# A change to a kernel

A Trainium2 kernel in Tile for eight cores. Each change is traced through the code before it is run; then its result is given, and at the end why.

## The inputs

From the reference program:

~~~python
kernel_name = 'mk_prb_d1_jaxref_r4_f7141c'
~~~

The reference program's inputs, by name, type and shape, before any split over the cores:

~~~text
L0_attn_input_tensor: bfloat16 [8, 512, 256]
L0_attn_ln_gamma: bfloat16 [256]
L0_attn_ln_beta: bfloat16 [256]
L0_attn_W_in: bfloat16 [256, 1160]
L0_attn_b_in: bfloat16 [1160]
L0_attn_A_log: bfloat16 [8]
L0_attn_D_skip: bfloat16 [8]
L0_attn_dt_bias: bfloat16 [8]
L0_attn_W_out: bfloat16 [512, 256]
L0_attn_b_out: bfloat16 [256]
L0_ffn_Wq: bfloat16 [256, 256]
L0_ffn_bq: bfloat16 [256]
L0_ffn_Wk: bfloat16 [256, 256]
L0_ffn_bk: bfloat16 [256]
L0_ffn_Wv: bfloat16 [256, 256]
L0_ffn_bv: bfloat16 [256]
L0_ffn_Wo: bfloat16 [256, 256]
L0_ffn_bo: bfloat16 [256]
L0_ffn_router_w: bfloat16 [256, 1]
L0_ffn_router_b: bfloat16 [1]
L0_ffn_W1: bfloat16 [4, 256, 1024]
L0_ffn_b1: bfloat16 [4, 1024]
L0_ffn_W2: bfloat16 [4, 1024, 256]
L0_ffn_b2: bfloat16 [4, 256]
L0_ffn_ln1_g: bfloat16 [256]
L0_ffn_ln1_b: bfloat16 [256]
L0_ffn_ln2_g: bfloat16 [256]
L0_ffn_ln2_b: bfloat16 [256]
~~~

## The kernel

This version passes the check below. Parts that the changes do not touch are left out, as marked.

~~~python
from concourse import bass, mybir
from concourse.bass import MemoryType
from concourse.libnrt import PhysicalAddress, physical_to_logical_core_id
from concourse.replica_groups import get_dma_mask_from_physical
BF = mybir.dt.bfloat16
F32 = mybir.dt.float32
F16 = mybir.dt.float16
I32 = mybir.dt.int32
ACT = mybir.ActivationFunctionType
OP = mybir.AluOpType
AX = mybir.AxisListType
EPS = 1e-5
def input_shard_spec():
    return {"L0_attn_input_tensor": (("core_a", "core_b", "hbm"), None, None)}
def bc(ap, dim, n):
    s = list(ap.shape)
    return ap.unsqueeze(dim).broadcast_to(s[:dim] + [n] + s[dim:])
def to_rank0(arm):
    rank = arm.logical % 8
    chip = arm.pa.phys - arm.pa.phys % 8
    (dst,) = [c for c in range(chip, chip + 8) if physical_to_logical_core_id(c, arm.node_id_4) == arm.logical - rank]
    pa = PhysicalAddress.from_phys(dst, node_id=arm.node_id_4)
    return rank, pa, (0xFFFF if rank == 0 else get_dma_mask_from_physical(arm.pa.phys, dst))
def kernel(tc, ins, outs):
    nc = tc.nc
    V, S, T, G = nc.vector, nc.scalar, nc.tensor, nc.gpsimd
    A = {k[8:]: v for k, v in ins.items() if k.startswith("L0_attn_")}
    F = {k[7:]: v for k, v in ins.items() if k.startswith("L0_ffn_")}
    x_in = A["input_tensor"]
    pid = nc.partition_id(engines=[mybir.EngineType.SP, mybir.EngineType.Pool])
    import contextlib
    es = contextlib.ExitStack()
# ... lines 33 to 38 stand in the diff
        def ct(shape, dt, name):
            return cst.tile(shape, dt, name=name, tag=name)
        def at(shape, dt, name):
            return pha.tile(shape, dt, name=name, tag=name)
        x_sb = ct([128, 4, 256], BF, "x_sb")
        def load_w(name, src, eng, kd, n):
            t = (at if name in ("win", "wq", "wkk", "wv", "wout") else ct)([128, kd, n], BF, name)
            eng.dma_start(out=t[:], in_=src.rearrange("(k p) n -> p k n", p=128))
            return t
        vr = ct([16, 128], BF, "vr")
        def row(r, src, n):
            nc.sync.dma_start(out=vr[r:r + n, :], in_=src.rearrange("(r c) -> r c", c=128))
        def bcast(name, src, n):
            t = ct([128, n], BF, name)
            nc.sync.dma_start(out=t[:], in_=bc(src, 0, 128))
            return t
        for tb in range(4):
            (nc.sync if tb % 2 == 0 else nc.scalar).dma_start(out=x_sb[:, tb, :], in_=x_in[0, tb * 128:(tb + 1) * 128, :])
        wq = load_w("wq", F["Wq"][:, :], nc.scalar, 2, 256)
        wkk = load_w("wkk", F["Wk"][:, :], nc.scalar, 2, 256)
        row(0, A["ln_gamma"][:], 2)
        row(2, A["ln_beta"][:], 2)
        row(6, F["bq"][:], 2)
        row(8, F["bk"][:], 2)
        row(10, F["bv"][:], 2)
        win = at([128, 2, 1160], BF, "win")
        nc.sync.dma_start(out=win[:, :, 1024:1160], in_=A["W_in"][:, 1024:1160].rearrange("(k p) n -> p k n", p=128))
        row(4, A["b_in"][1024:1152], 1)
# ... lines 67 to 86 left out
        b1l_b = bcast("b1l_b", F["ln1_b"][:], 256)
# ... lines 88 to 91 left out
        b2r = ct([128, 1024], BF, "b2r")
        V.memset(b2r[:], 0.0)
        nc.sync.dma_start(out=b2r[0:1, :], in_=F["b2"].rearrange("e n -> (e n)").unsqueeze(0))
        w1 = ct([128, 4, 2, 1024], BF, "w1")
        w2 = ct([128, 4, 8, 256], BF, "w2")
        for e in range(4):
            nc.sync.dma_start(out=w1[:, e], in_=F["W1"][e].rearrange("(k p) n -> p k n", p=128))
            nc.sync.dma_start(out=w2[:, e], in_=F["W2"][e].rearrange("(k p) n -> p k n", p=128))
        S.preload_act_table_set("natural_log_exp_and_others")
        one_bf = ct([128, 128], BF, "one_bf")
        V.memset(one_bf[:], 1.0)
        warm = ct([128, 512], BF, "warm")
        V.memset(warm[:], 1.0)
        one_h = ct([128, 128], F16, "one_h")
        V.memset(one_h[:], 1.0)
        ident = ct([128, 128], BF, "ident")
        G.affine_select(out=ident[:], in_=one_bf[:], pattern=[[-1, 128]], compare_op=OP.is_equal, fill=0.0, base=0, channel_multiplier=1)
        row0 = ct([128, 128], BF, "row0")
        G.affine_select(out=row0[:], in_=one_bf[:], pattern=[[0, 128]], compare_op=OP.is_ge, fill=0.0, base=0, channel_multiplier=-1)
        row1 = ct([128, 128], BF, "row1")
        G.affine_select(out=row1[:], in_=one_bf[:], pattern=[[0, 128]], compare_op=OP.is_ge, fill=0.0, base=1, channel_multiplier=-1)
        tri_bf = ct([128, 128], BF, "tri_bf")
        G.affine_select(out=tri_bf[:], in_=one_bf[:], pattern=[[1, 128]], compare_op=OP.is_ge, fill=0.0, base=0, channel_multiplier=-1)
        tri_h = ct([128, 128], F16, "tri_h")
        G.affine_select(out=tri_h[:], in_=one_h[:], pattern=[[1, 128]], compare_op=OP.is_ge, fill=0.0, base=0, channel_multiplier=-1)
        u_h = ct([128, 128], F16, "u_h")
        G.affine_select(out=u_h[:], in_=one_h[:], pattern=[[-1, 128]], compare_op=OP.is_gt, fill=0.0, base=0, channel_multiplier=1)
        hm = ct([128, 8], F32, "hm")
# ... lines 120 to 125 stand in the diff
            st = ct([128, n, 6], F32, name + "st")
            mv = ct([128, n, 2], F32, name + "mv")
            for i in range(n):
                V.bn_stats(out=st[:, i, :], in_=src(i))
            for i in range(n):
                V.bn_aggr(out=mv[:, i, :], in_=st[:, i, :])
            return mv
        psA = es_a.enter_context(tc.tile_pool(name="psA", bufs=3, space=MemoryType.PSUM))
        psS = es_a.enter_context(tc.tile_pool(name="psS", bufs=2, space=MemoryType.PSUM))
        psO = es_a.enter_context(tc.tile_pool(name="psO", bufs=1, space=MemoryType.PSUM))
        def pA(dt=F32, n=512):
            return psA.tile([128, n], dt, name="pA", tag="pA")
        wm = psS.tile([128, 4, 256], F32, name="sc", tag="sc")
        for i in range(14):
            T.matmul(wm[:, 0:2, :], lhsT=one_bf[:], rhs=warm[:], start=True, stop=True)
        mv = ln_stats(lambda i: x_sb[:, i, :], "x", 4)
        rs = ct([128, 8], F32, "rs")
        ve = ct([128, 8], F32, "ve")
        V.tensor_scalar(out=ve[:, 0:4], in0=mv[:, :, 1], scalar1=EPS, scalar2=None, op0=OP.add)
        V.scalar_tensor_tensor(out=ve[:, 4:8], in0=ve[:, 0:4], scalar=EPS, in1=mv[:, :, 1], op0=OP.mult, op1=OP.add)
        S.activation(out=ve[:], in_=ve[:], func=ACT.Ln)
        S.activation(out=rs[:], in_=ve[:], func=ACT.Exp, scale=-0.5)
        xn = ct([128, 4, 256], F32, "xn")
        xnb = at([128, 4, 256], BF, "xnb")
        nmb = at([128, 4, 256], BF, "nmb")
        for i in range(4):
            V.tensor_scalar(out=xnb[:, i, :], in0=x_sb[:, i, :], scalar1=mv[:, i, 0:1], scalar2=rs[:, i:i + 1], op0=OP.subtract, op1=OP.mult)
        xT = at([128, 2, 512], BF, "xT")
        uT = at([128, 2, 512], BF, "uT")
        for kd in range(2):
            pt = pA(BF, 1024)
            for tb in range(4):
                T.transpose(pt[:, tb * 128:(tb + 1) * 128], xnb[:, tb, kd * 128:(kd + 1) * 128], ident[:])
            S.copy(out=xT[:, kd, :], in_=pt[:, 0:512])
        vc = ct([128, 16], F32, "vc")
        pt = pA(BF, 1024)
        T.transpose(pt[:, 0:12], vr[0:12, :], ident[0:12, 0:12])
        V.tensor_copy(out=vc[:, 0:12], in_=pt[:, 0:12])
        b1c = ct([128, 32], F32, "b1c")
        def do_b1c():
            pt = pA(BF, 1024)
            T.transpose(pt[:, 0:32], vr2[:], ident[0:32, 0:32])
            V.tensor_copy(out=b1c[:], in_=pt[:, 0:32])
# ... lines 169 to 176 stand in the diff
            p = pA()
# ... lines 178 to 191 stand in the diff
                T.matmul(p[:, 0:256], lhsT=xT[:, kd, kb * 128:(kb + 1) * 128], rhs=wv[:, kd, :], start=(kd == 0), stop=(kd == 1))
            S.copy(out=vaug[:, kb, :, 0:16], in_=p[:, 0:256].rearrange("p (h d) -> p h d", d=16))
        do_q(0)
        do_k(0)
        wmb = psO.tile([128, 2, 8, 17], F32, name="o", tag="o")
# ... lines 197 to 204 stand in the diff
            do_v(kb)
        for kd in range(2):
            pt = pA(BF, 1024)
            for tb in range(4):
                T.transpose(pt[:, tb * 128:(tb + 1) * 128], nmb[:, tb, kd * 128:(kd + 1) * 128], ident[:])
            S.activation(out=uT[:, kd, :], in_=pt[:, 0:512], func=ACT.Identity, scale=vc[:, kd:kd + 1], bias=vc[:, 2 + kd:3 + kd])
        btm = at([128, 4, 128], BF, "btm")
        G.memset(btm[:], 0.0)
        dtp = ct([128, 4, 8], F32, "dtp")
        dbias = ct([128, 8], F32, "dbias")
        V.tensor_tensor(out=dbias[:], in0=binc_b[:, 128:136], in1=dtb_b[:], op=OP.add)
        for tb in range(4):
            p = pA()
            for kd in range(2):
                T.matmul(p[:, 0:136], lhsT=uT[:, kd, tb * 128:(tb + 1) * 128], rhs=win[:, kd, 1024:1160], start=(kd == 0), stop=(kd == 1))
            V.tensor_tensor(out=dtp[:, tb, :], in0=p[:, 128:136], in1=dbias[:], op=OP.add)
            V.tensor_tensor(out=btm[:, tb, 0:64], in0=p[:, 0:64], in1=binc_b[:, 0:64], op=OP.add)
        aneg = ct([128, 8], F32, "aneg")
        S.activation(out=aneg[:], in_=alog_b[:], func=ACT.Exp)
        dab = ct([128, 32], F32, "dab")
        dtv = ct([128, 4, 8], F32, "dtv")
        dtf = dtp[:].rearrange("p a b -> p (a b)")
        V.scalar_tensor_tensor(out=dab[:], in0=dtf, scalar=-1.0, in1=dtf, op0=OP.mult, op1=OP.min)
        S.activation(out=dab[:], in_=dab[:], func=ACT.Exp)
        S.activation(out=dab[:], in_=dab[:], func=ACT.Ln, bias=1.0)
        V.scalar_tensor_tensor(out=dtv[:].rearrange("p a b -> p (a b)"), in0=dtf, scalar=0.0, in1=dab[:], op0=OP.max, op1=OP.add)
        dta = ct([128, 4, 8], F16, "dta")
        dtt = ct([128, 4, 8], F32, "dtt")
        V.tensor_tensor(out=dtt[:], in0=dtv[:], in1=bc(aneg[:], 1, 4), op=OP.mult)
        V.tensor_scalar(out=dta[:], in0=dtt[:], scalar1=-1.0, scalar2=-60000.0, op0=OP.mult, op1=OP.max)
        pd = pA()
        dflat = dta[:].rearrange("p a b -> p (a b)")
        T.matmul(pd[:, 0:32], lhsT=tri_h[:], rhs=dflat, start=True, stop=True)
        T.matmul(pd[:, 32:64], lhsT=u_h[:], rhs=dflat, start=True, stop=True)
        T.matmul(pd[:, 64:96], lhsT=one_h[:], rhs=dflat, start=True, stop=True)
        dec = ct([128, 3, 4, 8], F32, "dec")
        S.activation(out=dec[:].rearrange("p a b c -> p (a b c)"), in_=pd[:, 0:96], func=ACT.Exp)
        attn = ct([128, 4, 256], BF, "attn")
        aT = ct([128, 2, 512], BF, "aT")
        x1 = ct([128, 4, 256], F32, "x1")
        x1T = ct([128, 2, 512], BF, "x1T")
        keys = ct([128, 4], F32, "keys")
        msk = ct([128, 4, 4], F32, "msk")
        l1 = ct([128, 4, 2], F32, "l1")
        rs1 = ct([128, 4], F32, "rs1")
        def ln1_a(tb, ps):
            pt = ps(BF, 1024)
            for kd in range(2):
                T.transpose(pt[:, kd * 128:(kd + 1) * 128], attn[:, tb, kd * 128:(kd + 1) * 128], ident[:])
            for kd in range(2):
                V.tensor_scalar(out=aT[:, kd, tb * 128:(tb + 1) * 128], in0=pt[:, kd * 128:(kd + 1) * 128], scalar1=vc[:, 10 + kd:11 + kd], scalar2=None, op0=OP.add)
            p = ps()
            T.matmul(p[:, 0:256], lhsT=row0[:], rhs=brow[:, 512:768], start=True, stop=False)
            for kd in range(2):
                T.matmul(p[:, 0:256], lhsT=aT[:, kd, tb * 128:(tb + 1) * 128], rhs=wo[:, kd, :], start=False, stop=(kd == 1))
            V.tensor_tensor(out=x1[:, tb, :], in0=p[:, 0:256], in1=xn[:, tb, :], op=OP.add)
            st = sm.tile([128, 6], F32, name="st", tag="st")
            V.bn_stats(out=st[:], in_=x1[:, tb, :])
            V.bn_aggr(out=l1[:, tb, :], in_=st[:])
        def rstd(dst, mvs, n):
            v2 = sm.tile([128, 4], F32, name="v2", tag="v2")
            V.tensor_scalar(out=v2[:, 0:n], in0=mvs, scalar1=EPS, scalar2=None, op0=OP.add)
            G.tensor_tensor(out=dst, in0=v2[:, 0:n], in1=nhalf[:, 0:n], op=OP.pow)
        def ln1_b(tb, ps, x1b_on_act):
            V.scalar_tensor_tensor(out=x1[:, tb, :], in0=x1[:, tb, :], scalar=l1[:, tb, 0:1], in1=g1_b[:], op0=OP.subtract, op1=OP.mult)
            V.scalar_tensor_tensor(out=x1[:, tb, :], in0=x1[:, tb, :], scalar=rs1[:, tb:tb + 1], in1=b1l_b[:], op0=OP.mult, op1=OP.add)
            x1b = sm.tile([128, 256], BF, name="x1b", tag="x1b")
            if x1b_on_act:
                S.copy(out=x1b[:], in_=x1[:, tb, :])
            else:
                G.tensor_copy(out=x1b[:], in_=x1[:, tb, :])
            pt = ps(BF, 1024)
            for kd in range(2):
                T.transpose(pt[:, kd * 128:(kd + 1) * 128], x1b[:, kd * 128:(kd + 1) * 128], ident[:])
            dst = x1T[:, :, tb * 128:(tb + 1) * 128]
            src = pt[:, 0:256].rearrange("p (k t) -> p k t", k=2)
            if x1b_on_act:
                S.copy(out=dst, in_=src)
            else:
                V.tensor_copy(out=dst, in_=src)
            kj = sm.tile([128, 256], F32, name="kj", tag="kj")
            V.scalar_tensor_tensor(out=kj[:], in0=x1[:, tb, :], scalar=1.0, in1=rw_b[:], op0=OP.mult, op1=OP.mult, accum_out=keys[:, tb:tb + 1])
        def router(half):
            hs = slice(half * 2, half * 2 + 2)
            kk = sm.tile([128, 2], F32, name="kk", tag="kk")
            V.tensor_scalar(out=kk[:], in0=keys[:, hs], scalar1=rb_b[:, 0:1], scalar2=None, op0=OP.add)
            ki = sm.tile([128, 2], I32, name="ki", tag="ki")
            kf = sm.tile([128, 2], F32, name="kf", tag="kf")
            gt = sm.tile([128, 2], F32, name="gt", tag="gt")
            V.tensor_copy(out=ki[:], in_=kk[:])
            V.tensor_copy(out=kf[:], in_=ki[:])
            V.tensor_tensor(out=gt[:], in0=kf[:], in1=kk[:], op=OP.is_gt)
            V.tensor_tensor(out=ki[:], in0=kf[:], in1=gt[:], op=OP.subtract)
            V.tensor_scalar(out=ki[:], in0=ki[:], scalar1=3, scalar2=None, op0=OP.bitwise_and)
            V.tensor_copy(out=kf[:], in_=ki[:])
            for e in range(4):
                V.tensor_scalar(out=msk[:, e, hs], in0=kf[:], scalar1=float(e), scalar2=None, op0=OP.is_equal)
        fill = []
        wcb = at([128, 2, 128], BF, "wcb")
        G.tensor_copy(out=wcb[:, :, 0:64], in_=win[:, :, 1088:1152])
        G.tensor_copy(out=wcb[:, :, 64:128], in_=win[:, :, 1024:1088])
        bT = at([128, 512], BF, "bT")
        cT = at([128, 512], BF, "cT")
        G.memset(bT[64:128, :], 0.0)
        def do_bc():
            p = pA()
            for kd in range(2):
                T.matmul(p[:], lhsT=win[:, kd, 1024:1152], rhs=uT[:, kd, :], start=(kd == 0), stop=(kd == 1))
            V.tensor_scalar(out=bT[0:64, :], in0=p[0:64, :], scalar1=vc[0:64, 4:5], scalar2=None, op0=OP.add)
            p = pA()
            for kd in range(2):
                T.matmul(p[:], lhsT=wcb[:, kd, :], rhs=uT[:, kd, :], start=(kd == 0), stop=(kd == 1))
            V.tensor_scalar(out=cT[:], in0=p[:], scalar1=vc[:, 5:6], scalar2=None, op0=OP.add)
        xs = at([128, 4, 512], BF, "xs")
        sz = at([128, 4, 512], BF, "sz")
        dtx = at([128, 4, 512], BF, "dtx")
        dtxe = at([128, 4, 512], BF, "dtxe")
        xd = at([128, 4, 512], BF, "xd")
# ... lines 323 to 325 left out
        def do_xs(tb):
            if tb == 0:
                V.tensor_tensor(out=ded[:], in0=dec[:, 1], in1=dtv[:], op=OP.mult)
            p = pA()
            for kd in range(2):
                T.matmul(p[:], lhsT=uT[:, kd, tb * 128:(tb + 1) * 128], rhs=win[:, kd, 512:1024], start=(kd == 0), stop=(kd == 1))
            V.tensor_tensor(out=xs[:, tb, :], in0=p[:], in1=bin_b[:], op=OP.add)
            G.tensor_tensor(out=hv(dtx[:, tb, :]), in0=hv(xs[:, tb, :]), in1=bc(dtv[:, tb, :], 2, 64), op=OP.mult)
            G.tensor_tensor(out=hv(dtxe[:, tb, :]), in0=hv(xs[:, tb, :]), in1=bc(ded[:, tb, :], 2, 64), op=OP.mult)
            G.tensor_tensor(out=hv(xd[:, tb, :]), in0=hv(xs[:, tb, :]), in1=bc(dsk_b[:], 2, 64), op=OP.mult)
        def do_z(tb):
            p = pA()
            T.matmul(p[:], lhsT=row0[:], rhs=brow[:, 0:512], start=True, stop=False)
            for kd in range(2):
                T.matmul(p[:], lhsT=uT[:, kd, tb * 128:(tb + 1) * 128], rhs=win[:, kd, 0:512], start=False, stop=(kd == 1))
            th = wk.tile([128, 512], BF, name="th", tag="th")
            S.activation(out=th[:], in_=p[:], func=ACT.Tanh, scale=0.5)
            V.scalar_tensor_tensor(out=sz[:, tb, :], in0=th[:], scalar=1.0, in1=p[:], op0=OP.add, op1=OP.mult)
        yT = at([128, 4, 512], BF, "yT")
        ss = {"bf": None, "f": None}
        drs = {}
        def do_dr(c):
            drs[c] = wk.tile([128, 8, 128], F16, name="dr", tag="dr")
            G.tensor_tensor(out=drs[c][:], in0=bc(tri_h[:], 1, 8), in1=bc(dta[:, c, :], 2, 128), op=OP.mult)
# ... lines 350 to 353 left out
        def do_gm(c):
            cs = slice(c * 128, (c + 1) * 128)
            pg = pA()
            T.matmul(pg[:, 0:128], lhsT=bT[:, cs], rhs=cT[:, cs], start=True, stop=True)
            gms[c] = wk.tile([128, 128], BF, name="gm", tag="gm")
            V.tensor_tensor(out=gms[c][:], in0=pg[:, 0:128], in1=tri_bf[:], op=OP.mult)
        def do_L(c, hh):
# ... lines 361 to 364 left out
            pl = pA()
            T.matmul(pl[:], lhsT=u_h[:], rhs=drs[c][:, hh * 4:hh * 4 + 4, :].rearrange("p a b -> p (a b)"), start=True, stop=True)
            S.activation(out=L[:, hh * 4:hh * 4 + 4, :].rearrange("p a b -> p (a b)"), in_=pl[:], func=ACT.Exp)
            V.tensor_tensor(out=M[:, hh * 4:hh * 4 + 4, :], in0=L[:, hh * 4:hh * 4 + 4, :], in1=bc(gms[c][:], 1, 4), op=OP.mult)
        def do_y(c):
            py = pA()
            for h in range(8):
                T.matmul(py[:, h * 64:(h + 1) * 64], lhsT=Ms[c][:, h, :], rhs=dtx[:, c, h * 64:(h + 1) * 64], start=True, stop=True)
            ys[c] = wk.tile([128, 512], BF, name="y", tag="y")
            V.tensor_tensor(out=ys[c][:], in0=py[:], in1=xd[:, c, :], op=OP.add)
        def do_inter(c):
            y = ys[c]
            if c > 0:
                pi = pA()
                T.matmul(pi[:], lhsT=cT[:, c * 128:(c + 1) * 128], rhs=ss["bf"][:], start=True, stop=True)
                yi = wk.tile([128, 512], BF, name="yi", tag="yi")
                V.tensor_tensor(out=hv(yi[:]), in0=hv(pi[:]), in1=bc(dec[:, 0, c, :], 2, 64), op=OP.mult)
                V.tensor_tensor(out=y[:], in0=y[:], in1=yi[:], op=OP.add)
            V.tensor_tensor(out=y[:], in0=y[:], in1=sz[:, c, :], op=OP.mult)
        def do_yT(c):
            pt = pA(BF, 1024)
            for j in range(4):
                T.transpose(pt[:, j * 128:(j + 1) * 128], ys[c][:, j * 128:(j + 1) * 128], ident[:])
            V.tensor_scalar(out=yT[:, :, c * 128:(c + 1) * 128], in0=pt[:, 0:512].rearrange("p (j t) -> p j t", j=4), scalar1=0.5, scalar2=None, op0=OP.mult)
        def do_state(c):
            ps = pA()
            T.matmul(ps[:], lhsT=btm[:, c, :], rhs=dtxe[:, c, :], start=True, stop=True)
            nf = wk.tile([128, 512], F32, name="st_f", tag="st_f")
            nb = wk.tile([128, 512], BF, name="st_bf", tag="st_bf")
            if ss["f"] is None:
                V.tensor_copy(out=nf[:], in_=ps[:])
            else:
                tmp = wk.tile([128, 512], F32, name="sttmp", tag="sttmp")
                G.tensor_tensor(out=hv(tmp[:]), in0=hv(ss["f"][:]), in1=bc(dec[:, 2, c, :], 2, 64), op=OP.mult)
                V.tensor_tensor(out=nf[:], in0=tmp[:], in1=ps[:], op=OP.add)
            G.tensor_copy(out=nb[:], in_=nf[:])
            ss["f"], ss["bf"] = nf, nb
        base = ct([128, 4, 256], F32, "base")
        xx = at([128, 4, 256], F32, "xx")
        def do_xn(i):
            G.tensor_scalar(out=xn[:, i, :], in0=x_sb[:, i, :], scalar1=mv[:, i, 0:1], scalar2=rs[:, i:i + 1], op0=OP.subtract, op1=OP.mult)
        def do_xx(i):
            G.tensor_tensor(out=xx[:, i, :], in0=x_sb[:, i, :], in1=xn[:, i, :], op=OP.add)
        def do_base(tb):
            p = pA()
            T.matmul(p[:, 0:256], lhsT=row1[:], rhs=brow[:, 768:1024], start=True, stop=False)
            for j in range(4):
                T.matmul(p[:, 0:256], lhsT=yT[:, j, tb * 128:(tb + 1) * 128], rhs=wout[:, j, :], start=False, stop=(j == 3))
            V.tensor_tensor(out=base[:, tb, :], in0=p[:, 0:256], in1=xx[:, tb, :], op=OP.add)
        f = fill.append
        f(lambda: (do_q(1), do_k(1), do_dr(0)))
        f(lambda: do_bc())
        def chunk_steps(c):
            return [
                lambda: do_xs(c),
                lambda: do_gm(c),
                lambda: (do_z(c), do_xn(c)),
                lambda: do_L(c, 0),
                lambda: (do_L(c, 1), do_dr(c + 1) if c < 3 else None),
                lambda: do_y(c),
                lambda: do_inter(c),
                lambda: (do_yT(c), do_xx(c)),
# ... lines 427 to 555 stand in the diff
            st = sm.tile([128, 6], F32, name="st", tag="st")
            V.bn_stats(out=st[:], in_=x1[:, tb, :])
            V.bn_aggr(out=l2[:, tb, :], in_=st[:])
            rstd(rs2[:, tb:tb + 1], l2[:, tb, 1:2], 1)
            V.scalar_tensor_tensor(out=x1[:, tb, :], in0=x1[:, tb, :], scalar=l2[:, tb, 0:1], in1=g2_b[:], op0=OP.subtract, op1=OP.mult)
            V.scalar_tensor_tensor(out=mine[:, tb, :], in0=x1[:, tb, :], scalar=rs2[:, tb:tb + 1], in1=base[:, tb, :], op0=OP.mult, op1=OP.add)
            for arm in tc.SwitchCoreId([mybir.EngineType.Pool]):
                rank, pa, mask = to_rank0(arm)
                cc.remote_dma(every[:, tb, rank, :], mine[:, tb, :], remote_sem=cc.sems[tb], pid=pa.pnc, routing_id=pa.rid, dma_engine_mask=mask)
# ... lines 565 to 582 stand in the diff
~~~

## The check

Each version is built for the chip and then run in the instruction-level simulator with its race detector on. The run must end, and the outputs must be finite and agree with the reference within bounds. A version can fail by a data race, a semaphore race, a deadlock, NaN or inf, wrong values, a read of memory that it has not written, or a refusal by the build. The simulator fills memory that was never written with NaN and refuses most reads of bytes that still belong to an earlier tile. Tile gives a tile its slot at its first write; tiles of one tag take their slots in the order in which the code first writes them, while other ready work may be reordered; a deadlock over slots is found when the kernel is built.

## Change 1, to the kernel above

~~~diff
--- before.py
+++ after.py
@@ -33,6 +33,7 @@
     with es:
         cst = es.enter_context(tc.tile_pool(name="cst", bufs=1))
         sm = es.enter_context(tc.tile_pool(name="sm", bufs=2))
+        hp = es.enter_context(tc.tile_pool(name="hp", bufs=2))
         es_a = contextlib.ExitStack()
         pha = es_a.enter_context(tc.tile_pool(name="pha", bufs=1))
         wk = es_a.enter_context(tc.tile_pool(name="wk", bufs=2))
@@ -120,6 +121,8 @@
         V.memset(hm[:], 1.0)
         G.affine_select(out=hm[:], in_=hm[:], pattern=[[-16, 8]], compare_op=OP.is_ge, fill=0.0, base=0, channel_multiplier=1)
         G.affine_select(out=hm[:], in_=hm[:], pattern=[[16, 8]], compare_op=OP.is_ge, fill=0.0, base=15, channel_multiplier=-1)
+        hmx = ct([128, 2], F32, "hmx")
+        V.tensor_reduce(out=hmx[:], in_=hm[:].rearrange("p (i j) -> p j i", j=2), axis=AX.X, op=OP.add)
         nhalf = ct([128, 8], F32, "nhalf")
         V.memset(nhalf[:], -0.5)
         def ln_stats(src, name, n):
@@ -169,8 +172,10 @@
         bq4 = ct([128, 2], F32, "bq4")
         V.tensor_scalar(out=bq4[:], in0=vc[:, 6:8], scalar1=0.25, scalar2=None, op0=OP.mult)
         qT = at([128, 2, 512], BF, "qT")
-        kT = at([128, 2, 512], BF, "kT")
-        kz = at([128, 16, 512], BF, "kz")
+        kz = at([128, 2, 2, 512], BF, "kz")
+        bkm = ct([128, 2, 2], F32, "bkm")
+        for j in range(2):
+            V.tensor_scalar(out=bkm[:, j, :], in0=vc[:, 8:10], scalar1=hmx[:, j:j + 1], scalar2=None, op0=OP.mult)
         vaug = at([128, 4, 16, 17], BF, "vaug")
         G.memset(vaug[:], 1.0)
         def proj_fm(w, m):
@@ -178,14 +183,13 @@
             for kd in range(2):
                 T.matmul(p[:], lhsT=w[:, kd, m * 128:(m + 1) * 128], rhs=xT[:, kd, :], start=(kd == 0), stop=(kd == 1))
             return p
-        def do_kz(h):
-            V.tensor_scalar(out=kz[:, h, :], in0=kT[:, h // 8, :], scalar1=hm[:, h % 8:h % 8 + 1], scalar2=None, op0=OP.mult)
         def do_q(m):
             p = proj_fm(wq, m)
             S.activation(out=qT[:, m, :], in_=p[:], func=ACT.Identity, bias=bq4[:, m:m + 1], scale=0.25)
         def do_k(m):
             p = proj_fm(wkk, m)
-            V.tensor_scalar(out=kT[:, m, :], in0=p[:], scalar1=vc[:, 8 + m:9 + m], scalar2=None, op0=OP.add)
+            for j in range(2):
+                V.tensor_scalar(out=kz[:, j, m, :], in0=p[:], scalar1=hmx[:, j:j + 1], scalar2=bkm[:, j, m:m + 1], op0=OP.mult, op1=OP.add)
         def do_v(kb):
             p = pA()
             for kd in range(2):
@@ -197,8 +201,6 @@
         wmf = wmb[:].rearrange("p a b c -> p (a b c)")
         for i in range(16):
             T.matmul(wmf[:, 0:256], lhsT=one_bf[:], rhs=warm[:, 0:256], start=True, stop=True)
-        for h in range(3):
-            do_kz(h)
         for i in range(4):
             V.tensor_scalar(out=nmb[:, i, :], in0=x_sb[:, i, :], scalar1=mv[:, i, 0:1], scalar2=rs[:, 4 + i:5 + i], op0=OP.subtract, op1=OP.mult)
         for kb in range(4):
@@ -427,129 +429,201 @@
             ] + ([lambda: do_state(c)] if c < 3 else []) + [lambda: do_base(c)]
         for c in range(4):
             fill += chunk_steps(c)
-        late = [
-            lambda: ln1_a(0, pA),
-            lambda: (ln1_a(1, pA), rstd(rs1[:, 0:2], l1[:, 0:2, 1], 2)),
-            lambda: ln1_b(0, pA, False),
-            lambda: ln1_b(1, pA, False),
-            lambda: (router(0), do_b1c()),
-        ]
-        pos = 30
-        for k, st in enumerate(late):
-            fill.insert(pos + 2 * k, st)
         o_sb = ct([128, 4, 16], F32, "o_rz")
-        ptp = es_a.enter_context(tc.tile_pool(name="ptp", bufs=4))
-        nfill = len(fill)
+        ptp = es_a.enter_context(tc.tile_pool(name="ptp", bufs=6))
+        lim = ct([128, 2, 2], F32, "lim")
+        bad = ct([128, 2], F32, "bad")
+        badb = ct([128, 2], BF, "badb")
+        bint = ct([1, 1], I32, "bint")
+        def check_z(half):
+            z = o_sb[:, half * 2:half * 2 + 2, :].rearrange("p a b -> p (a b)")
+            V.tensor_reduce(out=lim[:, half, 0:1], in_=z, axis=AX.X, op=OP.max)
+            V.tensor_reduce(out=lim[:, half, 1:2], in_=z, axis=AX.X, op=OP.min)
+            V.tensor_scalar(out=bad[:, half:half + 1], in0=lim[:, half, 1:2], scalar1=1e-30, scalar2=None, op0=OP.is_lt)
+            V.scalar_tensor_tensor(out=badb[:, half:half + 1], in0=lim[:, half, 0:1], scalar=1e20, in1=bad[:, half:half + 1], op0=OP.is_gt, op1=OP.add)
+        def flag():
+            pz = pA()
+            for half in range(2):
+                T.matmul(pz[0:1, 0:1], lhsT=one_bf[:, 0:1], rhs=badb[:, half:half + 1], start=(half == 0), stop=(half == 1))
+            V.tensor_copy(out=bint[:], in_=pz[0:1, 0:1])
+        def do_scores(half, m, j, kp):
+            sc = [psS.tile([128, 2, 2, 256], F32, name="sc", tag="sc") for _ in range(2)]
+            for k2 in range(2):
+                kb = kp * 2 + k2
+                for i in range(4):
+                    r = slice(32 * i, 32 * i + 32)
+                    T.matmul(sc[i // 2][:, i % 2, k2, :], lhsT=kz[r, j, m, kb * 128:(kb + 1) * 128], rhs=qT[r, m, half * 256:(half + 1) * 256], start=True, stop=True)
+            pts = []
+            for a in range(2):
+                pt = ptp.tile([128, 2, 2, 256], BF, name="pt", tag="pt")
+                S.activation(out=pt[:], in_=sc[a][:], func=ACT.Exp)
+                pts.append(pt)
+            return pts
+        os_ = {}
+        def do_pv(half, m, j, pts):
+            if j == 0:
+                os_[0] = psO.tile([128, 2, 8, 17], F32, name="o", tag="o")
+            o = os_[0]
+            for i in range(4):
+                h8 = 2 * i + j
+                for q in range(2):
+                    for kb in range(4):
+                        T.matmul(o[:, q, h8, :], lhsT=pts[kb // 2][i // 2][:, i % 2, kb % 2, q * 128:(q + 1) * 128], rhs=vaug[:, kb, m * 8 + h8, :], start=(kb == 0), stop=(kb == 3))
+            if j == 1:
+                qs = slice(half * 2, half * 2 + 2)
+                rz = o_sb[:, qs, m * 8:m * 8 + 8]
+                V.reciprocal(out=rz, in_=o[:, :, :, 16])
+                if m == 1:
+                    check_z(half)
+                V.tensor_tensor(out=attn[:, qs, m * 128:(m + 1) * 128].rearrange("p q (h d) -> p q h d", d=16), in0=o[:, :, :, 0:16], in1=bc(rz, 3, 16), op=OP.mult)
+        def relu(out, p, col, on_act):
+            if on_act:
+                S.activation(out=out, in_=p, func=ACT.Relu, bias=col)
+            else:
+                V.tensor_scalar(out=out, in0=p, scalar1=col, scalar2=0.0, op0=OP.add, op1=OP.max)
+        def ffn0(e):
+            box = {}
+            def up(f2):
+                if f2 == 0:
+                    box["h"] = hp.tile([128, 8, 256], BF, name="hT", tag="hT")
+                hT = box["h"]
+                p = pA()
+                for i in range(2):
+                    f = f2 * 2 + i
+                    for kd in range(2):
+                        T.matmul(p[:, i * 256:(i + 1) * 256], lhsT=w1[:, e, kd, f * 128:(f + 1) * 128], rhs=x1T[:, kd, 0:256], start=(kd == 0), stop=(kd == 1))
+                for i in range(2):
+                    f = f2 * 2 + i
+                    relu(hT[:, f, :], p[:, i * 256:(i + 1) * 256], b1c[:, e * 8 + f:e * 8 + f + 1], i == 0 and f2 % 2 == 1)
+            def down(q):
+                hT = box["h"]
+                p = pA()
+                T.matmul(p[:, 0:256], lhsT=row0[:], rhs=b2r[:, e * 256:(e + 1) * 256], start=True, stop=False)
+                for f in range(8):
+                    T.matmul(p[:, 0:256], lhsT=hT[:, f, q * 128:(q + 1) * 128], rhs=w2[:, e, f, :], start=False, stop=(f == 7))
+                V.scalar_tensor_tensor(out=x1[:, q, :], in0=p[:, 0:256], scalar=msk[:, e, q:q + 1], in1=x1[:, q, :], op0=OP.mult, op1=OP.add)
+            return [lambda: up(0), lambda: up(1), lambda: up(2), lambda: up(3), lambda: down(0), lambda: down(1)]
+        def ln1(half, ps):
+            tbs = (half * 2, half * 2 + 1)
+            return [
+                lambda: ln1_a(tbs[0], ps),
+                lambda: (ln1_a(tbs[1], ps), rstd(rs1[:, tbs[0]:tbs[0] + 2], l1[:, tbs[0]:tbs[0] + 2, 1], 2)),
+                lambda: ln1_b(tbs[0], ps, False),
+                lambda: ln1_b(tbs[1], ps, False),
+                lambda: router(half),
+            ]
+        def pF(dt=F32, n=1024):
+            return psS.tile([128, 2 * n if dt == BF else 1024], dt, name="sc", tag="sc")
+        def safe_softmax():
+            rv = nc.values_load(bint[0:1, 0:1], min_val=0, max_val=256)
+            kh = at([128, 1024], BF, "kh")
+            pf = at([128, 1024], BF, "pf")
+            nm = at([128, 1], F32, "nm")
+            rz = at([128, 1], F32, "rz")
+            hx = at([128, 8, 256], BF, "hx")
+            with tc.If(rv > 0, preferred_fallthrough_block=False):
+                for m in range(2):
+                    with tc.For_i(0, 8, 1) as h8:
+                        hd = h8 + m * 8
+                        V.tensor_tensor(out=kh[:, 512:1024], in0=kz[:, 0, m, :], in1=kz[:, 1, m, :], op=OP.add)
+                        V.tensor_scalar(out=kh[:, 0:512], in0=kh[:, 512:1024], scalar1=hm[:, bass.ds(h8, 1)], scalar2=None, op0=OP.mult)
+                        for qb in range(4):
+                            sc = pF()
+                            T.matmul(sc[:, 0:512], lhsT=qT[:, m, qb * 128:qb * 128 + 128], rhs=kh[:, 0:512], start=True, stop=True)
+                            V.tensor_reduce(out=nm[:], in_=sc[:, 0:512], axis=AX.X, op=OP.max, negate=True)
+                            S.activation(out=pf[:, 0:512], in_=sc[:, 0:512], func=ACT.Exp, bias=nm[:, 0:1])
+                            tp = pF(BF)
+                            for kb in range(4):
+                                T.transpose(tp[:, kb * 128:(kb + 1) * 128], pf[:, kb * 128:(kb + 1) * 128], ident[:])
+                            V.tensor_copy(out=pf[:, 512:1024], in_=tp[:, 0:512])
+                            o = pF()
+                            for kb in range(4):
+                                T.matmul(o[:, 0:17], lhsT=pf[:, 512 + kb * 128:512 + (kb + 1) * 128], rhs=vaug[:, kb, bass.ds(hd, 1), :].rearrange("p a b -> p (a b)"), start=(kb == 0), stop=(kb == 3))
+                            V.reciprocal(out=rz[:], in_=o[:, 16:17])
+                            V.tensor_scalar(out=attn[:, qb, bass.ds(hd * 16, 16)], in0=o[:, 0:16], scalar1=rz[:, 0:1], scalar2=None, op0=OP.mult)
+                for f in ln1(0, pF) + ln1(1, pF):
+                    f()
+                with tc.For_i(0, 4, 1) as e:
+                    for f in range(8):
+                        p = pF()
+                        for kd in range(2):
+                            T.matmul(p[:, 0:256], lhsT=w1[:, bass.ds(e, 1), kd, f * 128:(f + 1) * 128].rearrange("p a b -> p (a b)"), rhs=x1T[:, kd, 0:256], start=(kd == 0), stop=(kd == 1))
+                        V.tensor_scalar(out=hx[:, f, :], in0=p[:, 0:256], scalar1=b1c[:, bass.ds(e * 8 + f, 1)], scalar2=0.0, op0=OP.add, op1=OP.max)
+                    for q in range(2):
+                        p = pF()
+                        T.matmul(p[:, 0:256], lhsT=row0[:], rhs=b2r[:, bass.ds(e * 256, 256)], start=True, stop=False)
+                        for f in range(8):
+                            T.matmul(p[:, 0:256], lhsT=hx[:, f, q * 128:(q + 1) * 128], rhs=w2[:, bass.ds(e, 1), f, :].rearrange("p a b -> p (a b)"), start=False, stop=(f == 7))
+                        V.scalar_tensor_tensor(out=x1[:, q, :], in0=p[:, 0:256], scalar=msk[:, bass.ds(e, 1), q:q + 1].rearrange("p a b -> p (a b)"), in1=x1[:, q, :], op0=OP.mult, op1=OP.add)
+        late = ln1(0, pA)
+        tail = fill[32:]
+        fill = fill[:32]
+        while tail or late:
+            fill += tail[:2] + late[:1]
+            tail, late = tail[2:], late[1:]
+        fill.append(lambda: do_b1c())
+        ff = []
+        for e in range(4):
+            ff += ffn0(e)
+        fill += ff
+        upto = [4 * (s + 1) for s in range(8)]
+        for s in range(8, 16):
+            upto.append(min(32 + 6 * (s - 7), len(fill) - 10))
         done = 0
+        steps = [(half, m, j, kp) for half in range(2) for m in range(2) for j in range(2) for kp in range(2)]
         prev = None
-        def do_pv(half, h, o, pt):
-            g = h // 8
-            for q in range(2):
-                for kb in range(4):
-                    T.matmul(o[:, q, h % 8, :], lhsT=pt[:, kb, q * 128:(q + 1) * 128], rhs=vaug[:, kb, h, :], start=(kb == 0), stop=(kb == 3))
-            if h % 8 == 7:
-                qs = slice(half * 2, half * 2 + 2)
-                V.reciprocal(out=o_sb[:, qs, g * 8:g * 8 + 8], in_=o[:, :, :, 16])
-                if half == 1 and g == 1:
-                    check_z()
-                V.tensor_tensor(out=attn[:, qs, g * 128:(g + 1) * 128].rearrange("p q (h d) -> p q h d", d=16), in0=o[:, :, :, 0:16], in1=bc(o_sb[:, qs, g * 8:g * 8 + 8], 3, 16), op=OP.mult)
-        lim = ct([128, 2], F32, "lim")
-        bad = ct([128, 1], F32, "bad")
-        badb = ct([128, 1], BF, "badb")
-        def check_z():
-            z = o_sb[:].rearrange("p a b -> p (a b)")
-            V.tensor_reduce(out=lim[:, 0:1], in_=z, axis=AX.X, op=OP.max)
-            V.tensor_reduce(out=lim[:, 1:2], in_=z, axis=AX.X, op=OP.min)
-            V.tensor_scalar(out=bad[:], in0=lim[:, 1:2], scalar1=1e-30, scalar2=None, op0=OP.is_lt)
-            V.scalar_tensor_tensor(out=badb[:], in0=lim[:, 0:1], scalar=1e20, in1=bad[:], op0=OP.is_gt, op1=OP.add)
-        for half in range(2):
-            for h in range(16):
-                if h % 8 == 0:
-                    o = psO.tile([128, 2, 8, 17], F32, name="o", tag="o")
-                if half == 0 and h + 3 < 16:
-                    do_kz(h + 3)
-                sc = psS.tile([128, 4, 256], F32, name="sc", tag="sc")
-                for kb in range(4):
-                    T.matmul(sc[:, kb, :], lhsT=kz[:, h, kb * 128:(kb + 1) * 128], rhs=qT[:, h // 8, half * 256:(half + 1) * 256], start=True, stop=True)
-                pt = ptp.tile([128, 4, 256], BF, name="pt", tag="pt")
-                S.activation(out=pt[:], in_=sc[:], func=ACT.Exp)
-                ci = half * 16 + h
-                do_pv(half, h, o, pt)
-                want = min(nfill, ((ci + 1) * nfill + 30) // 31)
-                if half == 0:
-                    want = min(want, 28)
-                while done < want:
-                    fill[done]()
-                    done += 1
-        while done < nfill:
-            fill[done]()
-            done += 1
-        pz = pA()
-        T.matmul(pz[0:1, 0:1], lhsT=one_bf[:, 0:1], rhs=badb[:], start=True, stop=True)
-        bint = ct([1, 1], I32, "bint")
-        V.tensor_copy(out=bint[:], in_=pz[0:1, 0:1])
-        rv = nc.values_load(bint[0:1, 0:1], min_val=0, max_val=256)
-        with tc.If(rv > 0, preferred_fallthrough_block=False):
-            with tc.For_i(0, 8, 1) as h8:
-                for m in range(2):
-                    hd = h8 + m * 8
-                    of = psO.tile([128, 2, 8, 17], F32, name="o", tag="o")
-                    for qb in range(4):
-                        sc = psS.tile([128, 4, 256], F32, name="sc", tag="sc")
-                        sf = sc[:].rearrange("p a b -> p (a b)")
-                        T.matmul(sf[:, 0:512], lhsT=qT[:, m, qb * 128:(qb + 1) * 128], rhs=kz[:, bass.ds(hd, 1), :].rearrange("p a b -> p (a b)"), start=True, stop=True)
-                        nm = ptp.tile([128, 1], F32, name="nm", tag="nm")
-                        V.tensor_reduce(out=nm[:], in_=sf[:, 0:512], axis=AX.X, op=OP.max, negate=True)
-                        pt = ptp.tile([128, 4, 256], BF, name="pt", tag="pt")
-                        pf = pt[:].rearrange("p a b -> p (a b)")
-                        S.activation(out=pf[:, 0:512], in_=sf[:, 0:512], func=ACT.Exp, bias=nm[:, 0:1])
-                        tp = pA(BF, 1024)
-                        for kb in range(4):
-                            T.transpose(tp[:, kb * 128:(kb + 1) * 128], pf[:, kb * 128:(kb + 1) * 128], ident[:])
-                        V.tensor_copy(out=pf[:, 512:1024], in_=tp[:, 0:512])
-                        for kb in range(4):
-                            T.matmul(of[:, 0, qb, :], lhsT=pf[:, 512 + kb * 128:512 + (kb + 1) * 128], rhs=vaug[:, kb, bass.ds(hd, 1), :].rearrange("p a b -> p (a b)"), start=(kb == 0), stop=(kb == 3))
-                    rz = ptp.tile([128, 4], F32, name="rz", tag="rz")
-                    V.reciprocal(out=rz[:], in_=of[:, 0, 0:4, 16])
-                    V.tensor_tensor(out=attn[:, :, bass.ds(hd * 16, 16)], in0=of[:, 0, 0:4, 0:16], in1=bc(rz[:], 2, 16), op=OP.mult)
-            for tb in range(2):
-                ln1_a(tb, pA)
-            rstd(rs1[:, 0:2], l1[:, 0:2, 1], 2)
-            for tb in range(2):
-                ln1_b(tb, pA, False)
-            router(0)
+        cur = []
+        for s, (half, m, j, kp) in enumerate(steps):
+            cur.append(do_scores(half, m, j, kp))
+            if prev is not None:
+                do_pv(*prev)
+                prev = None
+            if kp == 1:
+                prev = (half, m, j, cur)
+                cur = []
+            while done < upto[s]:
+                fill[done]()
+                done += 1
+        do_pv(*prev)
+        late = ln1(1, pA)
+        late.insert(2, flag)
+        rest = fill[done:]
+        while rest or late:
+            for f in rest[:1] + late[:1]:
+                f()
+            rest, late = rest[1:], late[1:]
+        safe_softmax()
         es_a.close()
+        psW = es.enter_context(tc.tile_pool(name="psW", bufs=3, space=MemoryType.PSUM))
         psB = es.enter_context(tc.tile_pool(name="psB", bufs=4, space=MemoryType.PSUM))
-        psW = es.enter_context(tc.tile_pool(name="psW", bufs=3, space=MemoryType.PSUM))
-        hp = es.enter_context(tc.tile_pool(name="hp", bufs=2))
         def pB(dt=F32, n=512):
             return psB.tile([128, n], dt, name="pB", tag="pB")
         mine = ct([128, 4, 256], BF, "mine")
         l2 = ct([128, 4, 2], F32, "l2")
         rs2 = ct([128, 4], F32, "rs2")
-        def ffn(half, e):
-            hs = slice(half * 256, half * 256 + 256)
-            hT = hp.tile([128, 8, 256], BF, name="hT", tag="hT")
-            for f2 in range(4):
-                p = pB()
-                for i in range(2):
-                    f = f2 * 2 + i
-                    for kd in range(2):
-                        T.matmul(p[:, i * 256:(i + 1) * 256], lhsT=w1[:, e, kd, f * 128:(f + 1) * 128], rhs=x1T[:, kd, hs], start=(kd == 0), stop=(kd == 1))
-                for i in range(2):
-                    f = f2 * 2 + i
-                    col = b1c[:, e * 8 + f:e * 8 + f + 1]
-                    if i == 0 or (half == 0 and e == 0):
-                        S.activation(out=hT[:, f, :], in_=p[:, i * 256:(i + 1) * 256], func=ACT.Relu, bias=col)
-                    else:
-                        V.tensor_scalar(out=hT[:, f, :], in0=p[:, i * 256:(i + 1) * 256], scalar1=col, scalar2=0.0, op0=OP.add, op1=OP.max)
-            for q in range(2):
-                tb = half * 2 + q
+        def ffn1(tb, e):
+            ts = slice(tb * 128, tb * 128 + 128)
+            box = []
+            def up():
+                hT = hp.tile([128, 8, 256], BF, name="hT", tag="hT")
+                box.append(hT)
+                for f4 in range(2):
+                    p = pB()
+                    for i in range(4):
+                        f = f4 * 4 + i
+                        for kd in range(2):
+                            T.matmul(p[:, i * 128:(i + 1) * 128], lhsT=w1[:, e, kd, f * 128:(f + 1) * 128], rhs=x1T[:, kd, ts], start=(kd == 0), stop=(kd == 1))
+                    for i in range(4):
+                        f = f4 * 4 + i
+                        relu(hT[:, f, 0:128], p[:, i * 128:(i + 1) * 128], b1c[:, e * 8 + f:e * 8 + f + 1], f % 2 == 0)
+            def down():
+                hT = box[0]
                 p = psW.tile([128, 256], F32, name="pW", tag="pW")
                 T.matmul(p[:], lhsT=row0[:], rhs=b2r[:, e * 256:(e + 1) * 256], start=True, stop=False)
                 for f in range(8):
-                    T.matmul(p[:], lhsT=hT[:, f, q * 128:(q + 1) * 128], rhs=w2[:, e, f, :], start=False, stop=(f == 7))
+                    T.matmul(p[:], lhsT=hT[:, f, 0:128], rhs=w2[:, e, f, :], start=False, stop=(f == 7))
                 V.scalar_tensor_tensor(out=x1[:, tb, :], in0=p[:], scalar=msk[:, e, tb:tb + 1], in1=x1[:, tb, :], op0=OP.mult, op1=OP.add)
+            return up, down
         every = ct([128, 4, 8, 256], BF, "every")
         cc = es.enter_context(tc.collective(replica_groups=[list(range(8))], shared_outs=[every[:]], sems=4))
         def ln2(tb):
@@ -565,18 +639,15 @@
             with tc.If(pid == 0):
                 cc.wait_inc(cc.sems[tb], 96, acquire=[every[:, tb]])
                 nc.sync.dma_start(out=outs[0][:, tb * 128:(tb + 1) * 128, :].rearrange("r p d -> p r d"), in_=every[:, tb])
-        for tb in (2, 3):
-            ln1_a(tb, pB)
-        rstd(rs1[:, 2:4], l1[:, 2:4, 1], 2)
-        ffn(0, 0)
-        for tb in (2, 3):
-            ln1_b(tb, pB, True)
-        router(1)
-        for e in range(1, 4):
-            ffn(0, e)
-        ln2(0)
-        ln2(1)
-        for e in range(4):
-            ffn(1, e)
-        ln2(2)
+        units = [(tb, *ffn1(tb, e)) for tb in (2, 3) for e in range(4)]
+        units[0][1]()
+        for n, (tb, up, down) in enumerate(units):
+            if n + 1 < len(units):
+                units[n + 1][1]()
+            down()
+            if n == 0:
+                ln2(0)
+                ln2(1)
+            if n == 3:
+                ln2(2)
         ln2(3)
~~~

### Trace

1. Hunks in order.
- Pool `hp` (bufs 2) opens before `es_a`.
- `hmx` [128,2] is reduced from `hm`.
- `kz` shrinks to [128,2,2,512]; `kT` and `do_kz` go; `bkm` is added; `do_k` writes `kz` directly.
- The three early `do_kz` calls go.
- The main loop is rewritten: four 32-row score matmuls, `ptp` bufs 4 to 6, `o` shared by two parities, two-part `check_z`, `flag`, `ffn0` in the fill list, a larger `If` body, `psW` opened before `psB`, `ffn1` per token block.
- The ending becomes a list of `units` with `ln2` calls interleaved.

2. Does `hmx` hold the parity mask? `hm[p,i]` is 1 for 16i <= p <= 16i+15. The view `"p (i j) -> p j i", j=2` sums over i, so `hmx[p,j]` = 1 when p//16 has parity j. Partition 5 gives (1,0), partition 20 gives (0,1). Input and output are F32. `hm` is finished by the two `affine_select` lines above it.

3. `do_k`: `p*hmx + bkm`, with `bkm = vc[:, 8:10]*hmx`, equals (p+bk)*mask. `vc[:, 0:12]` is copied earlier and its columns 8 and 9 are `bk`. Both pointer scalars are F32, so they share a dtype, as the Trainium skill requires of two [P,1] scalars in one VectorE instruction. Only one tensor input comes from PSUM. `do_k(0)` precedes the loop; `do_k(1)` is in fill[0], run at s=0, and m=1 is first read at s=4.

4. Row-tiled scores: do two row tiles write one bank? Each `sc` tile is [128,2,2,256] F32 = 4 KiB, two banks; `sc[i // 2][:, i % 2, k2, :]` puts i=0 in tile 0 bank 0, i=1 in tile 0 bank 1, i=2 in tile 1 bank 0, i=3 in tile 1 bank 1. k2=0 and k2=1 share a bank but use the same row tile, offsets 0 and 1024 bytes. The skill's PSUM page forbids different row tiles in one bank at once; here each bank has one row tile, and the next tile in the slot waits for the Exp that reads all of it. Starts 0/32/64/96 are named legal on the TensorE page.

5. Heads: partitions 32i+16j belong to h8 = 2i+j, the other 16 rows of the strip being zero in `kz`. `do_pv` reads `pts[kb // 2][i // 2][:, i % 2, kb % 2, ...]`; kb=3, i=2 is kp 1, tile 1, half 0, k2 1, the place where `do_scores` put it. `vaug[:, kb, m * 8 + h8, :]` agrees. Values are right.

6. `ptp` slots: s=0 takes tiles 1-2, s=1 takes 3-4, s=2 takes 5-6, then `do_pv` of tiles 1-4. s=3 takes two slots of tiles 1-4, freed by matmuls already issued. s=14 and 15 repeat this; the last `do_pv(*prev)` follows the loop. No cycle.

7. `o`: first written at j=0, read by VectorE after j=1. Groups (h8, q) each finish kb 0..3 before the next `start`, so clearing the bank's bits harms none of them. The next `o` is first written in the next j=0 `do_pv`, after the reciprocal and multiply have been issued. PSUM total: 3 + 2*2 + 1 = 8 banks; later 3 + 4.

8. Fill list: 2 + 10+10+10+9 = 41. `fill[:32]` is chunks 0 to 2, tail is 9. Five rounds give 9 + 5, so 46; `do_b1c` makes 47; 24 ffn steps make 71. `upto`: 4..32, then 38, 44, 50, 56, 61 and 61 onwards. Is `attn` for half 0 finished before `ln1_a(0)` at index 34? `do_pv(0,1,1)` runs at s=8 before that step's fills, which are 32..37. Yes. `do_xn(0)` and `do_xn(1)` lie in chunks 0 and 1. `b1c`, `msk[:, :, 0:2]` and `x1T[:, :, 0:256]` all precede index 47.

9. `check_z(0)` runs at s=8, when m=0 and m=1 of half 0 are both in `o_sb`; `check_z(1)` runs in the final `do_pv`. `flag` is the third of the late steps, after both, and `values_load` follows it. With a start/stop pair over the two `badb` columns the ordinary value is 0.

10. `ffn0`: `hT` first written at up(0), read through down(1), two slots, four tiles in order. `p` halves are closed groups. ACT and VectorE both read one bank in `relu`; Tile orders same-bank accesses of two engines. `rest` holds the last ten steps, e=2 up(2) onwards, interleaved with `ln1(1)` on other `x1` blocks.

11. Safe branch: `kh` sums both parities and then masks with `hm[:, h8]`, written before it is read. `pF` gives 4 KiB tiles, with at most two live: `o` takes the slot of `sc` after the Exp has read it. It redoes `ln1` for both halves, which rewrites `x1`, then re-runs the experts on blocks 0 and 1; right, since `ffn1` comes afterwards. Register-offset stationary operands and pointer scalars are new (`w1[:, bass.ds(e, 1), ...]`, `b1c[:, bass.ds(e * 8 + f, 1)]`). Does a rule forbid them? The Trainium skill does not say, so this stays open. `kh` and `pf` also take their slots inside a loop and outlive it; whether the builder objects is not shown either.

12. Space. Bytes per partition before: `kz` 16384 + `kT` 2048 + `ptp` 8192. After: 4096 + 12288 + `hp` 8192 + `kh` 2048 + `pf` 2048 + `hx` 4096. Growth is about 6 KiB while phase A is open. The printed tiles come to roughly cst 85 KB, pha 67 KB, wk 29 KB, sm 3.5 KB, ptp 12 KB and hp 8 KB, near 205 KB, against about 208 KiB usable on the SBUF page. Lines 67 to 91 are partly unseen, so an exact total cannot be formed; it fits by several KiB.

13. Ending: `units[0]` up; n=0: up 1, down 0, `ln2(0)`, `ln2(1)`. Blocks 0 and 1 of `x1` are final after `ffn0`. n=1: up 2 needs the slot of unit 0, whose down is issued. n=3: down of (tb 2, e 3), then `ln2(2)`, with unit 4's `hT` alive across the `If`; it is only read later. n=7 finishes tb 3, then `ln2(3)`. `cc.sems[tb]` is still one per block, with 96 unchanged.

14. Weighing. No certain fault appears. The riskiest new access is the row-tiled score write, closed by `sc[i // 2][:, i % 2, k2, :]`, one row tile per bank. What remains is a build refusal, over space or over register-offset operands in the `If`. The forecast is a pass.

Verdict before the run: it passes the check (chance of passing: 70 in 100).

### Result

The version passed the check.

## Why change 1 passed

A near version deadlocked:

~~~text
concourse.bass_interp.DeadlockException: Deadlock detected!
Tile pt_1122 (needed by I-1108, BassTileConditionalBlock from kernel.py::518) is waiting for a slot of tag 'pt' (without tag= or offset=, a tile's tag is its name) of pool 'ptp' (bufs=6); only 2 of that tag's slots are held (by pt_1022, pt_1024), but this control-flow block can't start until as many are free as its body uses.
If the tiles on a line above must be live at the same time, raise bufs= for their tag or give some of them another tag.
Core 0, ins I-1265, InstMatmult from kernel.py::493 deadlocked waiting for instruction I-1245, InstTensorCopy from kernel.py::286 to complete in instruction I-1265
[cut]
~~~

From that version to this one (the hunks that bear on the fault; 3 others are left out):

~~~diff
--- before.py
+++ after.py
@@ -512,35 +513,47 @@
                 lambda: router(half),
             ]
-        def guard(half):
-            return lambda: safe_softmax(half)
-        def safe_softmax(half):
-            rv = nc.values_load(bint[0:1, half:half + 1], min_val=0, max_val=256)
+        def pF(dt=F32, n=1024):
+            return psS.tile([128, 2 * n if dt == BF else 1024], dt, name="sc", tag="sc")
+        def safe_softmax():
+            rv = nc.values_load(bint[0:1, 0:1], min_val=0, max_val=256)
+            kh = at([128, 1024], BF, "kh")
+            pf = at([128, 1024], BF, "pf")
+            nm = at([128, 1], F32, "nm")
+            rz = at([128, 1], F32, "rz")
+            hx = at([128, 8, 256], BF, "hx")
             with tc.If(rv > 0, preferred_fallthrough_block=False):
-                with tc.For_i(0, 8, 1) as h8:
-                    for m in range(2):
+                for m in range(2):
+                    with tc.For_i(0, 8, 1) as h8:
                         hd = h8 + m * 8
-                        of = psO.tile([128, 2, 8, 17], F32, name="o", tag="o")
-                        kh = ptp.tile([128, 1024], BF, name="pt", tag="pt")
                         V.tensor_tensor(out=kh[:, 512:1024], in0=kz[:, 0, m, :], in1=kz[:, 1, m, :], op=OP.add)
                         V.tensor_scalar(out=kh[:, 0:512], in0=kh[:, 512:1024], scalar1=hm[:, bass.ds(h8, 1)], scalar2=None, op0=OP.mult)
-                        for qb in range(2):
-                            q0 = half * 256 + qb * 128
-                            sc = psS.tile([128, 1024], F32, name="sc", tag="sc")
-                            T.matmul(sc[:, 0:512], lhsT=qT[:, m, q0:q0 + 128], rhs=kh[:, 0:512], start=True, stop=True)
-                            nm = ptp.tile([128, 1], F32, name="nm", tag="nm")
+                        for qb in range(4):
+                            sc = pF()
+                            T.matmul(sc[:, 0:512], lhsT=qT[:, m, qb * 128:qb * 128 + 128], rhs=kh[:, 0:512], start=True, stop=True)
                             V.tensor_reduce(out=nm[:], in_=sc[:, 0:512], axis=AX.X, op=OP.max, negate=True)
-                            pf = ptp.tile([128, 1024], BF, name="pt", tag="pt")
                             S.activation(out=pf[:, 0:512], in_=sc[:, 0:512], func=ACT.Exp, bias=nm[:, 0:1])
-                            tp = pA(BF, 1024)
+                            tp = pF(BF)
                             for kb in range(4):
                                 T.transpose(tp[:, kb * 128:(kb + 1) * 128], pf[:, kb * 128:(kb + 1) * 128], ident[:])
                             V.tensor_copy(out=pf[:, 512:1024], in_=tp[:, 0:512])
+                            o = pF()
                             for kb in range(4):
-                                T.matmul(of[:, 0, qb, :], lhsT=pf[:, 512 + kb * 128:512 + (kb + 1) * 128], rhs=vaug[:, kb, bass.ds(hd, 1), :].rearrange("p a b -> p (a b)"), start=(kb == 0), stop=(kb == 3))
-                        rz = ptp.tile([128, 2], F32, name="rz", tag="rz")
-                        V.reciprocal(out=rz[:], in_=of[:, 0, 0:2, 16])
-                        V.tensor_tensor(out=attn[:, half * 2:half * 2 + 2, bass.ds(hd * 16, 16)], in0=of[:, 0, 0:2, 0:16], in1=bc(rz[:], 2, 16), op=OP.mult)
-                for f in ln1(half, pA):
+                                T.matmul(o[:, 0:17], lhsT=pf[:, 512 + kb * 128:512 + (kb + 1) * 128], rhs=vaug[:, kb, bass.ds(hd, 1), :].rearrange("p a b -> p (a b)"), start=(kb == 0), stop=(kb == 3))
+                            V.reciprocal(out=rz[:], in_=o[:, 16:17])
+                            V.tensor_scalar(out=attn[:, qb, bass.ds(hd * 16, 16)], in0=o[:, 0:16], scalar1=rz[:, 0:1], scalar2=None, op0=OP.mult)
+                for f in ln1(0, pF) + ln1(1, pF):
                     f()
+                with tc.For_i(0, 4, 1) as e:
+                    for f in range(8):
+                        p = pF()
+                        for kd in range(2):
+                            T.matmul(p[:, 0:256], lhsT=w1[:, bass.ds(e, 1), kd, f * 128:(f + 1) * 128].rearrange("p a b -> p (a b)"), rhs=x1T[:, kd, 0:256], start=(kd == 0), stop=(kd == 1))
+                        V.tensor_scalar(out=hx[:, f, :], in0=p[:, 0:256], scalar1=b1c[:, bass.ds(e * 8 + f, 1)], scalar2=0.0, op0=OP.add, op1=OP.max)
+                    for q in range(2):
+                        p = pF()
+                        T.matmul(p[:, 0:256], lhsT=row0[:], rhs=b2r[:, bass.ds(e * 256, 256)], start=True, stop=False)
+                        for f in range(8):
+                            T.matmul(p[:, 0:256], lhsT=hx[:, f, q * 128:(q + 1) * 128], rhs=w2[:, bass.ds(e, 1), f, :].rearrange("p a b -> p (a b)"), start=False, stop=(f == 7))
+                        V.scalar_tensor_tensor(out=x1[:, q, :], in0=p[:, 0:256], scalar=msk[:, bass.ds(e, 1), q:q + 1].rearrange("p a b -> p (a b)"), in1=x1[:, q, :], op0=OP.mult, op1=OP.add)
         late = ln1(0, pA)
         tail = fill[32:]
@@ -549,8 +562,5 @@
             fill += tail[:2] + late[:1]
             tail, late = tail[2:], late[1:]
-        fill.insert(34, lambda: flag(0))
         fill.append(lambda: do_b1c())
-        fill.append(guard(0))
-        n1 = len(fill)
         ff = []
         for e in range(4):
@@ -583,8 +593,8 @@
                 f()
             rest, late = rest[1:], late[1:]
-        safe_softmax(1)
+        safe_softmax()
         es_a.close()
+        psW = es.enter_context(tc.tile_pool(name="psW", bufs=3, space=MemoryType.PSUM))
         psB = es.enter_context(tc.tile_pool(name="psB", bufs=4, space=MemoryType.PSUM))
-        psW = es.enter_context(tc.tile_pool(name="psW", bufs=3, space=MemoryType.PSUM))
         def pB(dt=F32, n=512):
             return psB.tile([128, n], dt, name="pB", tag="pB")
~~~

The near version broke at the `If`. The message states the rule: a control-flow block cannot start until as many slots of a tag are free as its body uses.

In the near version `guard(0)` sat in `fill`. Its list is 32 + 14 + `flag(0)` + `do_b1c` = 48 steps, so the guard is index 48. The near version's `upto` is not printed; with the one printed here the guard would run at s=10 (`upto` 50), where `do_scores(1, 0, 1, 0)` has just filled two `pt` tiles, read only by the `do_pv` at s=12, after the guard. The two held tiles that the message counts fit such a step with kp=0; these are likely pt_1022 and pt_1024. The body wrote `kh` plus two `pf` for each of two m: six `pt` tiles, enough to take all six slots of `bufs=6`. By the message the four free slots were too few, and the two held ones are released only by work that the code puts after the block. Likely `of` in `psO` (one slot) was blocked too, since `o` is open between j=0 and j=1; the printed part of the message does not say.

This version calls `safe_softmax()` once, after the last `do_pv(*prev)` and the drained `rest`. Its scratch is `at` tiles with tags of their own (`kh`, `pf`, `nm`, `rz`, `hx`), and PSUM comes from `pF`, where the earlier `sc` tiles of `do_scores` have all been read by Exp. `ln1` and `router` still take `sm` tiles. No slot of tag `pt` or `o` is used inside the block.

The trace in hindsight. The forecast was right. Step 6 (slots of `ptp`) and the two-live count of step 11 come nearest to the point, but neither asked whether the `If` can start while tiles of a tag its body uses are held. Step 14 named the row-tiled score write as riskiest, and for the `If` only space and register-offset operands; the near version broke at the `If` over slots, which step 14 did not name. The recount agrees: 41, 46, 47, 71 fill steps, `upto` 61, growth 6144 bytes.

Step 12 rested partly on left-out lines. The pass settles for the checker its space doubt and step 11's two: register-offset operands, and `kh`/`pf` first written inside a loop. It settles nothing about the chip, and with the ordinary value 0 of step 9 the body of the `If` is built but not executed, so its values stay untested.

To carry over. When a conditional block is placed inside a software-pipelined loop, count for each pool tag its body uses the slots held at that point by tiles that the body does not use and whose last reader has to come after the block; if the slots the body uses (at most `bufs`, however many tiles it writes) plus those held exceed `bufs`, the block can never start.
